# A change to a kernel

A Trainium2 kernel in raw Bass. Each change is traced through the code before it is run; then its result is given, and at the end why.

## The inputs

From the reference program:

~~~python
kernel_name = 'mk_hybrid_d1_jaxref_r8_f8b460'
~~~

The reference program's inputs, by name, type and shape:

~~~text
L0_attn_a_x: float32 [4, 1024, 128]
L0_attn_a_Wqkv: float32 [128, 384]
L0_attn_a_bqkv: float32 [384]
L0_attn_a_Wout: float32 [128, 128]
L0_attn_a_bout: float32 [128]
L0_attn_b_W_qkv: float32 [128, 384]
L0_attn_b_b_qkv: float32 [384]
L0_attn_b_W_out: float32 [128, 128]
L0_attn_b_b_out: float32 [128]
L0_ffn_w_gate: int32 [384, 128]
L0_ffn_w_up: int32 [384, 128]
L0_ffn_w_down: int32 [128, 384]
~~~

## The kernel

This version passes the check below. Parts that the changes do not touch are left out, as marked.

~~~python
from contextlib import ExitStack
import concourse.bass as bass
from concourse import mybir
from concourse.alu_op_type import AluOpType as ALU
ACT = mybir.ActivationFunctionType
F32 = mybir.dt.float32
BF16 = mybir.dt.bfloat16
F32R = mybir.dt.float32r
I32 = mybir.dt.int32
AX_X = mybir.AxisListType.X
P = 128
B, S, E, H = 4, 1024, 128, 16
HD = E // H
HIDDEN = 384
FB = HIDDEN // P
EPS = 1e-5
DEQUANT = 1.0 / 127.0
SCORE_SCALE = float(HD) ** -0.5
MASKED = -1.0e30
LOWEST = -3.0e38
TILES = B * S // P
CHUNK = 512
TPC = CHUNK // P
CHUNKS = B * S // CHUNK
KB = S // P
HG = 4
GROUPS = H // HG
WINDOWS = B * GROUPS
PARTS = 2
PD = PARTS * HD
TILE_ROWS = 64
PAIRS = HG // 2
GUARD_ROW = 2 * PD
SHIFT_PARTS = 2
SHIFT_ROW = TILE_ROWS - SHIFT_PARTS
JOB_ROWS = SHIFT_ROW
SCORE_ROWS = TILE_ROWS
VH = HD + 1
VW = KB * HG * VH
VPAD = 32 - VH
BUFS = 3
PROBS = 6
PROB_STEPS = PROBS // 2
SEM_DMA = 16
class Plan:
    def __init__(self, causal, heads, unit_ring, job_ring, alternate, order, jobs_ahead, sums_behind, project_at):
        self.causal, self.heads, self.unit_ring, self.job_ring = causal, heads, unit_ring, job_ring
        self.project_at = project_at
# ... lines 49 to 59 left out
        for f in range(2):
            for qb in range(TPC):
                width = (TPC * f + qb + 1) * P if causal else S
                tiles = [(c, kh) for r in range(PAIRS) for kh in range(2) for c in (2 * r, 2 * r + 1)] if alternate \
                    else [(c, kh) for c in range(HG) for kh in range(2)]
                for c, kh in tiles:
                    w = min(width - kh * CHUNK, CHUNK)
                    if w > 0:
                        stream.append((f, c, qb, kh, w, causal and kh * CHUNK + w == width))
        self.last_of_half = [[x for x in stream if x[0] == f][-1] for f in range(2)]
        units = [(s, h) for s in range(n) for h in heads]
        assert order.count("j") == len(stream) and order.count("s") == len(units) and order.count("p") == n
        ends = {"H": ("shift", 0, 1), "h": ("shift", 1, 0), "N": ("norm", 0, 0), "n": ("norm", -1, 1)}
        self.walk = []
        jobs = taken = 0
        last_unit = {}
        for turn in range(-1, WINDOWS + 1):
            j, u, k = jobs_ahead, 0, -sums_behind
            for letter in order:
                if letter == "j":
                    w, x = turn + j // len(stream), stream[j % len(stream)]
                    j += 1
                    if 0 <= w < WINDOWS:
                        self.walk.append(("job", w, jobs, x))
                        jobs += 1
                elif letter == "s":
                    w, x = turn, units[u]
                    u += 1
                    if 0 <= w < WINDOWS:
                        self.walk.append(("scores", w, taken, x))
                        last_unit[w, x[0]] = taken
                        taken += 1
                elif letter == "p":
                    w, x = turn + k // n, k % n
                    k += 1
                    if 0 <= w < WINDOWS:
                        self.walk.append(("sums", w, last_unit[w, x], x))
                else:
                    kind, dw, f = ends[letter]
                    if 0 <= turn + dw < WINDOWS:
                        self.walk.append((kind, turn + dw, taken, f))
                        taken += 1
        self.jobs_all, self.units_all = jobs, taken
    def bank(self, unit):
        return unit % self.unit_ring * len(self.heads[0])
    def ends_half(self, job):
        return job in self.last_of_half
PAIR_UNITS, HEAD_UNITS = ((0, 1), (2, 3)), ((0,), (1,), (2,), (3,))
PLANS = [Plan(causal=False, heads=HEAD_UNITS, unit_ring=3, job_ring=4, alternate=False,
              order="jsjjsspjssjsjpjsjsjnsjjsspjssjsjpjsjsjsjjsspjssjsjpHjsjsjsjjsspjssjsjpjsjsjsjjsspjssjsjpjsjsjNsjjsspjssjsjpjsjsjsjjsspjssjsjphjsjsjsjjsspjssjsjpjsjs",
              jobs_ahead=48, sums_behind=2, project_at=(9, 11, 14)),
         Plan(causal=True, heads=PAIR_UNITS, unit_ring=2, job_ring=3, alternate=True,
              order="sjjsjpjsjsjpjjjHsjjsjpjsjjspjjsjsjsjjnjjspjsjsjjpjsjjsjpjjsjsjpjjsjNjjsphjjspjjjspjjspjs",
              jobs_ahead=44, sums_behind=1, project_at=(4, 6, 10))]
def transformer_pair_kernel(nc, x_in, wqkv_a, bqkv_a, wout_a, bout_a, wqkv_b, bqkv_b, wout_b, bout_b,
                            w_gate, w_up, w_down, out):
    x_tiles = x_in.rearrange("b (t p) e -> p (b t) e", p=P)
    out_tiles = out.rearrange("b (t p) e -> p (b t) e", p=P)
    STORES = 2 * PARTS * SEM_DMA
    LOADS = 2 * 7 * SEM_DMA
    q_parts = nc.dram_tensor("q_parts", [WINDOWS, HG, PD, S], F32, kind="Internal").ap()
    k_parts = nc.dram_tensor("k_parts", [WINDOWS, HG, PD, S], F32, kind="Internal").ap()
    with ExitStack() as ctx:
        def sb(name, shape, dt):
            return ctx.enter_context(nc.sbuf_tensor(name, shape, dt))
        def sem(name):
            return ctx.enter_context(nc.semaphore(name))
        psum = ctx.enter_context(nc.psum_tensor("psum", [P, 8, CHUNK], F32))
# ... lines 128 to 130 left out
        stats = sb("stats", [P, 3, TPC, 6], F32)
        moments = sb("moments", [P, 3, 6, TPC], F32)
        power = sb("power", [P, TILES], F32)
        xn = sb("xn", [P, 2, TPC, E], F32)
# ... lines 135 to 138 left out
        parts = sb("parts", [P, 2, PARTS, 2, CHUNK], F32)
        v = sb("v", [P, WINDOWS * VW + VPAD], F32)
        qop = sb("qop", [P, BUFS, 2, PAIRS, CHUNK], F32)
        kop = sb("kop", [P, BUFS, PAIRS, S], F32)
        probs = sb("probs", [P, PROBS, 2, CHUNK], F32)
        junk = sb("junk", [P, 4, CHUNK], BF16)
        maxima = sb("maxima", [P, 2, HG, TPC, 2], F32)
        negmax = sb("negmax", [P, 2, HG * TPC], F32)
        zeros = sb("zeros", [P, HG * TPC], F32)
        shift = sb("shift", [P, 2, 2, SHIFT_PARTS, PAIRS, TPC], BF16)
        shift_rows = sb("shift_rows", [SHIFT_PARTS * HG * TPC, 2, P], F32)
        sums = sb("sums", [P, 2, CHUNK], F32)
        att_raw = sb("att_raw", [P, 2, TPC, HG, VH], F32)
        rden = sb("rden", [P, 2, TPC, HG], F32)
        att = sb("att", [P, WINDOWS, KB, HG * HD], F32)
        ot = sb("ot", [P, TPC, E], F32)
        ot_t = sb("ot_t", [P, CHUNK], F32)
# ... lines 156 to 210 left out
        sums_ready = sem("sums_ready")
        rden_ready = sem("rden_ready")
        att_ready = sem("att_ready")
        ot_ready = sem("ot_ready")
        ot_psum = sem("ot_psum")
# ... lines 216 to 224 left out
        def wait(eng, s, value):
            if isinstance(value, int) and value <= 0:
                return
            eng.wait_ge(s, value)
        def pipeline(eng, body, first=0):
            for n in range(first, CHUNKS):
                body(n, n % 2, n)
        def stages(layer, m):
            return m + 2 < CHUNKS, 0 <= m + 1 < CHUNKS, m >= 0, m >= 0 and layer == 0
        block = ctx.enter_context(nc.Block())
        @block.sync
        def _(sp):
            def load_x(c, loaded):
                sp.dma_start(x[:, c * TPC:(c + 1) * TPC, :], x_tiles[:, c * TPC:(c + 1) * TPC, :]).then_inc(loaded, SEM_DMA)
# ... lines 239 to 251 left out
            def store_parts(layer, i, half):
                n = layer * CHUNKS + i * 2 + half
                cols, sequence = slice(half * CHUNK, (half + 1) * CHUNK), bass.ds(i, 1)
                q_dst = q_parts.rearrange("(b g) h (i d) t -> b i (g h) d t", g=GROUPS, d=HD)
                k_dst = k_parts.rearrange("(b g) h (i d) t -> b i (g h) d t", g=GROUPS, d=HD)
                for k, ready in enumerate((part1_ready, part2_ready)):
                    sp.wait_ge(ready, n + 1)
                    sp.dma_start(q_dst[sequence, k, :, :, cols].rearrange("o h d t -> (o h) d t"),
                                 parts[:, half, k, 0, :]).then_inc(parts_stored[half], SEM_DMA)
                    sp.dma_start(k_dst[sequence, k, :, :, cols].rearrange("o h d t -> (o h) d t"),
                                 parts[:, half, k, 1, :]).then_inc(parts_stored[half], SEM_DMA)
            def load_operands(w, buf):
                q_heads = q_parts[bass.ds(w, 1)].rearrange("o (r i) d t -> i d (o r) t", i=2)
                k_heads = k_parts[bass.ds(w, 1)].rearrange("o (r i) d t -> i d (o r) t", i=2)
                for i in range(2):
                    base = TILE_ROWS * i
                    for f in range(2):
                        for row in (base, base + PD):
                            sp.dma_start(qop[row:row + PD, buf, f],
                                         q_heads[i, :, :, f * CHUNK:(f + 1) * CHUNK]).then_inc(operands_loaded[buf], SEM_DMA)
                    for row, part in ((base, slice(0, PD)), (base + PD, slice(HD, PD)), (base + PD + HD, slice(0, HD))):
                        sp.dma_start(kop[row:row + part.stop - part.start, buf], k_heads[i, part]).then_inc(operands_loaded[buf], SEM_DMA)
            for layer, plan in enumerate(PLANS):
# ... lines 275 to 279 left out
                if layer == 0:
                    sp.wait_ge(ones_ready, 2)
                    sp.wait_ge(operands_zeroed, 2)
                load_operands(0, 0)
                for i in range(B // 2, B):
                    for half in range(2):
                        store_parts(layer, i, half)
                for p in range(2):
                    sp.wait_ge(parts_stored[p], (layer + 1) * B * STORES)
                load_operands(1, 1)
                unit_base = layer * PLANS[0].units_all
                sums_base = layer * WINDOWS * PLANS[0].n
                def shift_to_operand(f, buf, unit):
                    sp.wait_ge(probs_ready, unit + 1)
                    for i in range(2):
                        row, half = TILE_ROWS * i + SHIFT_ROW, SHIFT_PARTS * PAIRS * TPC
                        dst = qop[row:row + SHIFT_PARTS, buf, f]
                        sp.dma_start(dst, shift_rows[half * i:half * (i + 1), f, :]).then_inc(shift_loaded[f], SEM_DMA)
                for kind, w, number, f in plan.walk:
                    if kind == "shift":
                        shift_to_operand(f, w % BUFS, unit_base + number)
                        if f == 1 and w + 2 < WINDOWS:
                            wait(sp, sums_done, sums_base + w * plan.n)
                            load_operands(w + 2, (w + 2) % BUFS)
            for c in range(CHUNKS):
                sp.wait_ge(x_new, CHUNKS + c + 1)
                sp.dma_start(out_tiles[:, c * TPC:(c + 1) * TPC, :], x[:, c * TPC:(c + 1) * TPC, :]).then_inc(stored, SEM_DMA)
            sp.wait_ge(stored, CHUNKS * SEM_DMA)
        @block.gpsimd
        def _(pool):
            nc.gpsimd.memset(zeros[:], 0.0).then_inc(zeroed, 1)
            nc.gpsimd.memset(ident[:], 0.0).then_inc(zeroed, 1)
            nc.gpsimd.memset(mask[:], 0.0).then_inc(zeroed, 1)
            nc.gpsimd.memset(key_mask[:], 0.0).then_inc(zeroed, 1)
            nc.gpsimd.memset(half_ident[:], 0.0).then_inc(zeroed, 1)
            nc.gpsimd.memset(ones[:], 1.0)
            nc.gpsimd.memset(power[:], -0.5)
            pool.wait_ge(zeroed, 5)
            nc.gpsimd.affine_select(out=ident[:], in_=ident[:], compare_op=ALU.not_equal, fill=1.0, base=0,
                                    pattern=[[-1, P]], channel_multiplier=1).then_inc(zeroed, 1)
            nc.gpsimd.affine_select(out=mask[:, CHUNK - P:], in_=mask[:, CHUNK - P:], compare_op=ALU.is_ge, fill=MASKED, base=0,
                                    pattern=[[-1, P]], channel_multiplier=1).then_inc(zeroed, 1)
            pool.wait_ge(zeroed, 7)
            for i in range(2):
                rows = slice(TILE_ROWS * i, TILE_ROWS * (i + 1))
                nc.gpsimd.affine_select(out=key_mask[rows], in_=key_mask[rows], compare_op=ALU.is_ge, fill=MASKED, base=0,
                                        pattern=[[TILE_ROWS, 2], [-1, P]], channel_multiplier=1).then_inc(zeroed, 1)
                pool.wait_ge(zeroed, 8 + 2 * i)
                nc.gpsimd.affine_select(out=half_ident[rows], in_=half_ident[rows], compare_op=ALU.not_equal, fill=1.0, base=0,
                                        pattern=[[-1, TILE_ROWS]], channel_multiplier=1).then_inc(zeroed, 1)
                pool.wait_ge(zeroed, 9 + 2 * i)
            nc.gpsimd.tensor_copy(ident_bf[:], ident[:]).then_inc(consts_ready, 1)
            def inverse_deviation(k, mo, count):
                pool.wait_ge(var_ready[k], count)
                nc.gpsimd.tensor_tensor(mo[:, 1], mo[:, 5], power[:, 0:mo.shape[-1]], ALU.pow).then_inc(rstd_ready[k], 1)
            inverse_deviation(2, first_moments[:, :, 0:TPC], 1)
            nc.gpsimd.memset(v[:], 1.0).then_inc(v_set, 1)
            inverse_deviation(2, first_moments[:, :, TPC:2 * TPC], 2)
            pool.wait_ge(rstd_ready[2], 2)
            for i in range(2):
                row = TILE_ROWS * i + GUARD_ROW
                nc.gpsimd.memset(kop[row:row + SCORE_ROWS - GUARD_ROW], 1.0).then_inc(ones_ready, 1)
                pool.wait_ge(ones_ready, i + 1)
            inverse_deviation(2, first_moments[:, :, 2 * TPC:], 3)
            for layer, plan in enumerate(PLANS):
                pool.wait_ge(v_ready, (layer + 1) * CHUNKS)
                half_base = layer * 2 * WINDOWS
                def split_shift(w, f):
                    half = half_base + 2 * w + f
                    pool.wait_ge(negmax_ready, half + 1)
                    whole = negmax[:, f, :].rearrange("p (r i t) -> p i r t", r=PAIRS, i=2)
                    nothing = zeros[:].rearrange("p (r i t) -> p i r t", r=PAIRS, i=2)
                    nc.gpsimd.tensor_tensor(shift[:, f, :, 0], whole, nothing, ALU.add).then_inc(shift_begun, 1)
                    pool.wait_ge(shift_begun, half + 1)
                    nc.gpsimd.tensor_tensor(shift[:, f, :, 1], whole, shift[:, f, :, 0], ALU.subtract).then_inc(shift_ready, 1)
                for kind, w, number, f in plan.walk:
                    if kind == "shift":
                        split_shift(w, f)
                        if (w, f) == (0, 1):
                            pool.wait_ge(xn_ready[0], (layer + 1) * CHUNKS)
                            nc.gpsimd.tensor_tensor(x[:], x[:], bvo[:, layer, 1:2, :].broadcast_to([P, TILES, E]), ALU.add).then_inc(x_biased, 1)
                inverse_deviation(1, moments[:, 2], layer * CHUNKS + 1)
                def middle(n, buf, m):
                    out_stage, _, _, qkv_stage = stages(layer, m)
                    g = layer * CHUNKS + n
                    if qkv_stage:
                        inverse_deviation(0, moments[:, buf], g + 1)
                    if out_stage:
                        inverse_deviation(1, moments[:, 2], g + 3)
                pipeline(pool, middle, -1)
        @block.scalar
        def _(act):
            act.wait_ge(zeroed, 1)
            for i in range(2):
                rows = slice(TILE_ROWS * i + GUARD_ROW, TILE_ROWS * i + SCORE_ROWS)
                nc.scalar.copy(qop[rows].rearrange("p u f r t -> p (u f r t)").bitcast(F32R),
                               zeros[rows, 0:1].broadcast_to([SCORE_ROWS - GUARD_ROW, BUFS * PAIRS * S])).then_inc(operands_zeroed, 1)
            act.wait_ge(setup_psum, 1)
            nc.scalar.copy(bqk[:].rearrange("p l t -> p (l t)"), psum[:, 6, 0:4])
            nc.scalar.copy(bvo[:].rearrange("p l t e -> p (l t e)"), psum[:, 7, :]).then_inc(setup_ready, 1)
            def copy_xt(g, buf, bank):
                act.wait_ge(xt_psum[0], g + 1)
                wait(act, qkv_psum, 3 * (g - 1))
                nc.scalar.copy(xt[:, buf, :], psum[:, bank, :]).then_inc(xt_ready[0], 1)
            def take_qk(layer, g, buf, banks):
                for t in range(2):
                    act.wait_ge(qkv_psum, 3 * g + t + 1)
                    if t == 0:
                        wait(act, part2_ready, g - 1)
                    nc.scalar.activation(qk[:, buf, t, :], psum[:, banks + t, :], ACT.Identity,
                                         bias=bqk[:, layer, t:t + 1]).then_inc(qk_ready, 1)
                act.wait_ge(qk_ready, 2 * (g + 1))
                wait(act, parts_stored[buf], (g - buf) * (STORES // 2))
                nc.scalar.copy(parts[:, buf, 0].bitcast(F32R), qk[:, buf]).then_inc(part1_ready, 1)
            copy_xt(0, 0, 0)
            def first_chunk(n, buf, m):
                if m + 1 < CHUNKS:
                    copy_xt(n + 1, 1 - buf, 1 - buf)
                take_qk(0, n, buf, 2 + 3 * buf)
            pipeline(act, first_chunk)
            for layer, plan in enumerate(PLANS):
                unit_base = layer * PLANS[0].units_all
                sums_base = layer * WINDOWS * PLANS[0].n
                half_base = layer * 2 * WINDOWS
                def exp_unit(w, number, s, heads):
                    f, j, c0 = plan.steps[s]
                    bank, step = plan.bank(number), w * plan.n + s
                    slot = (2 * step + heads[0] // 2) % PROBS
                    act.wait_ge(scores_ready, unit_base + number + 1)
                    if heads[0] == 0 and step >= PROB_STEPS:
                        act.wait_ge(sums_done, sums_base + step + 1 - PROB_STEPS)
                    nc.scalar.activation(probs[:, slot, heads[0] % 2:heads[-1] % 2 + 1, c0:], psum[:, bank:bank + len(heads), c0:],
                                         ACT.Exp, scale=SCORE_SCALE).then_inc(probs_ready, 1)
                def copy_sums(w, f):
                    act.wait_ge(sums_done, sums_base + w * plan.n + plan.half_end[f] + 1)
                    nc.scalar.copy(sums[:, f, :], psum[:, 7, :]).then_inc(sums_ready, 1)
                def copy_unit(w, kind, f, number):
                    bank = plan.bank(number)
                    act.wait_ge(scores_ready, unit_base + number + 1)
                    if kind == "shift":
                        rows = SHIFT_PARTS * HG * TPC
                        nc.scalar.copy(shift_rows[:, f, :], psum[0:rows, bank, 0:P // 2].bitcast(BF16)).then_inc(probs_ready, 1)
                    else:
                        act.wait_ge(att_ready, half_base + 2 * w + f + 1)
                        src = psum[:, bank, :].rearrange("p (t h m) -> p t h m", t=TPC, h=HG)[:, :, :, 0:VH]
                        nc.scalar.copy(att_raw[:, f], src).then_inc(probs_ready, 1)
                def gather_heads(n, buf):
                    g = layer * CHUNKS + n
                    wait(act, ot_psum, g)
                    windows_of = bass.ds((n - buf) * (GROUPS // 2), GROUPS) if not isinstance(n, int) else \
                        slice(n // 2 * GROUPS, (n // 2 + 1) * GROUPS)
                    src = att[:, windows_of, TPC * buf:TPC * (buf + 1), :].rearrange("p g t e -> p t g e")
                    nc.scalar.copy(ot[:].rearrange("p t (g e) -> p t g e", g=GROUPS), src).then_inc(ot_ready, 1)
                def copy_ot(n, bank):
                    g = layer * CHUNKS + n
                    act.wait_ge(ot_psum, g + 1)
                    wait(act, oproj_psum, g)
                    nc.scalar.copy(ot_t[:], psum[:, bank, :]).then_inc(ot_t_ready, 1)
                def copy_ffn_xt(n, bank):
                    g = layer * CHUNKS + n
                    act.wait_ge(xt_psum[1], g + 1)
                    wait(act, gate_up_psum, 2 * FB * g)
                    nc.scalar.copy(ffn_xt[:], psum[:, bank, :]).then_inc(xt_ready[1], 1)
                def early_chunk(i):
                    if i == plan.project_at[0] - 1:
                        act.wait_ge(att_ready, half_base + 2 * GROUPS + 2)
                        gather_heads(0, 0)
                    if i == plan.project_at[0]:
                        copy_ot(0, 4)
                    if i == plan.project_at[2]:
                        copy_ffn_xt(0, 4)
                        gather_heads(1, 1)
                if layer == 0:
                    for k in range(3):
                        act.wait_ge(setup_psum, 2 + k)
                        nc.scalar.copy(wffn[:, k].rearrange("p c d -> p (c d)"), psum[:, k, 0:HIDDEN]).then_inc(setup_ready, 1)
                for kind, w, number, what in plan.walk:
                    if kind == "scores":
                        s, heads = what
                        exp_unit(w, number, s, heads)
                        if w == WINDOWS - 1 and heads == plan.heads[-1]:
                            early_chunk(s)
                    elif kind == "sums" and what in plan.half_end:
                        copy_sums(w, plan.half_end.index(what))
                    elif kind in ("shift", "norm"):
                        copy_unit(w, kind, what, number)
                def silu(g, buf, c):
                    act.wait_ge(gate_up_psum, 2 * FB * g + 2 * c + 1)
                    if c == 0:
                        wait(act, down_psum, g)
                    nc.scalar.activation(hid[:, c, :], psum[:, 2 + 2 * (c % 2), :], ACT.Silu).then_inc(silu_ready, 1)
                def middle(n, buf, m):
                    out_stage, ffn_stage, _, qkv_stage = stages(layer, m)
                    g = layer * CHUNKS + n
                    if out_stage:
                        if m == 0:
                            act.wait_ge(att_ready, half_base + 2 * WINDOWS + 2)
                        if m >= 0:
                            gather_heads(n + 2, buf)
                        copy_ot(n + 2, 0)
                    if ffn_stage:
                        silu(g + 1, buf, 0)
                        silu(g + 1, buf, 1)
                        silu(g + 1, buf, 2)
                    if qkv_stage:
                        copy_xt(g + CHUNKS, buf, 1)
                        take_qk(1, g + CHUNKS, buf, 4)
                    if out_stage:
                        copy_ffn_xt(n + 2, 0)
                pipeline(act, middle, -1)
        @block.vector
        def _(dve):
            dve.sem_inc(att_ready, 2)
            def row_moments(k, st, mo, first_tile, tiles, count):
                for t in range(tiles):
                    ins = nc.vector.bn_stats(st[:, t, :], x[:, bass.ds(first_tile + t, 1), :].rearrange("p o e -> p (o e)"))
                ins.then_inc(moment_steps[k], 1)
                s = st.rearrange("p t s -> p s t")
                dve.wait_ge(moment_steps[k], 3 * count + 1)
                nc.vector.tensor_tensor(mo[:, 2], s[:, 1], s[:, 4], ALU.add)
                nc.vector.tensor_tensor(mo[:, 3], s[:, 1], s[:, 4], ALU.subtract)
                nc.vector.tensor_tensor(mo[:, 4], s[:, 2], s[:, 5], ALU.add).then_inc(moment_steps[k], 1)
                dve.wait_ge(moment_steps[k], 3 * count + 2)
                nc.vector.tensor_scalar(mo[:, 0], mo[:, 2], 0.5, None, ALU.mult)
                nc.vector.tensor_scalar(mo[:, 4], mo[:, 4], 1.0 / E, EPS, ALU.mult, ALU.add)
                nc.vector.scalar_tensor_tensor(out=mo[:, 3], in0=mo[:, 3], scalar=0.25, in1=mo[:, 3],
                                               op0=ALU.mult, op1=ALU.mult).then_inc(moment_steps[k], 1)
                dve.wait_ge(moment_steps[k], 3 * count + 3)
                nc.vector.tensor_tensor(mo[:, 5], mo[:, 3], mo[:, 4], ALU.add).then_inc(var_ready[k], 1)
            def normalise(k, n, mo, column, out, before):
                wait(dve, xt_psum[k], before)
                for t in range(TPC):
                    ins = nc.vector.tensor_scalar(out[:, t, :], x[:, bass.ds(n * TPC + t, 1), :].rearrange("p o e -> p (o e)"),
                                                  mo[:, 0, bass.ds(column + t, 1)], mo[:, 1, bass.ds(column + t, 1)],
                                                  ALU.subtract, ALU.mult)
                ins.then_inc(xn_ready[k], 1)
            def add_to_x(n, bank, done):
                tiles = bass.ds(n * TPC, TPC)
                nc.vector.tensor_tensor(x[:, tiles, :], psum[:, bank, :].rearrange("p (t e) -> p t e", e=E), x[:, tiles, :],
                                        ALU.add).then_inc(done, 1)
            def split_chunk(layer, n, buf, v_bank):
                g = layer * CHUNKS + n
                dve.wait_ge(qkv_psum, 3 * (g + 1))
                bv = bvo[:, layer, 0, :].rearrange("p (g c d) -> p g c d", g=GROUPS, d=HD)
                vb = v[:, bass.ds((n - buf) * (GROUPS * VW // 2), GROUPS * VW)].rearrange("p (g k c d) -> p g k c d", g=GROUPS, k=KB, d=VH)
                for t in range(TPC):
                    src = psum[:, v_bank, t * P:(t + 1) * P].rearrange("p (g c d) -> p g c d", g=GROUPS, d=HD)
                    ins = nc.vector.tensor_tensor(vb[:, :, TPC * buf + t, :, 0:HD], src, bv, ALU.add)
                ins.then_inc(v_ready, 1)
                dve.wait_ge(part1_ready, g + 1)
                wait(dve, parts_stored[buf], (g - buf) * (STORES // 2))
                nc.vector.tensor_tensor(parts[:, buf, 1], qk[:, buf], parts[:, buf, 0], ALU.subtract).then_inc(part2_ready, 1)
            def order_columns(l):
                for dst, src in ((wqkv[:, l], wqkv_raw[:, l]), (bias_row[0:1, l, 0:3], bias_raw[:, l])):
                    ins = nc.vector.tensor_copy(dst.rearrange("p t (h d) -> p t h d", d=HD),
                                                src.rearrange("p (h t d) -> p t h d", t=3, d=HD))
                ins.then_inc(wqkv_ready, 1)
            def first_row_moments(n, chunks, count):
                tiles = slice(n * TPC, (n + chunks) * TPC)
                row_moments(2, first_stats[:, tiles], first_moments[:, :, tiles], n * TPC, chunks * TPC, count)
# ... lines 540 to 555 left out
            def first_chunk(n, buf, m):
                if m + 2 < CHUNKS:
                    normalise(0, n + 2, first_moments, (n + 2) * TPC, xn[:, buf], n + 1)
                split_chunk(0, n, buf, 4 + 3 * buf)
            pipeline(dve, first_chunk)
            dve.wait_ge(other_weights_loaded, 5 * SEM_DMA)
            nc.vector.tensor_scalar(wflt, wint, DEQUANT, None, ALU.mult).then_inc(wflt_ready, 1)
            for layer, plan in enumerate(PLANS):
                job_base = layer * PLANS[0].jobs_all
                unit_base = layer * PLANS[0].units_all
                half_base = layer * 2 * WINDOWS
                def run_job(job, number):
                    f, c, qb, kh, width, diagonal = job
                    slot = number % plan.job_ring
                    src, dst = psum[:, plan.job_bank + slot, 0:width], maxima[:, f, c, qb, kh:kh + 1]
                    dve.wait_ge(ring_full, job_base + number + 1)
                    if diagonal:
                        dve.sem_inc(begun, 1)
                        nc.vector.tensor_tensor_reduce(out=junk[:, slot, 0:width], in0=src, in1=mask[:, CHUNK - width:], scale=1.0,
                                                       scalar=LOWEST, op0=ALU.add, op1=ALU.max, accum_out=dst).then_inc(ring_free, 1)
                    else:
                        nc.vector.tensor_reduce(dst, src, AX_X, ALU.max).then_inc(ring_free, 1)
                def negate_max(f, index):
                    dve.wait_ge(ring_free, index)
                    src = maxima[:, f, :, :, 0:1] if plan.causal and f == 0 else maxima[:, f]
                    nc.vector.tensor_reduce(negmax[:, f, :].rearrange("p (h t) -> p h t", h=HG), src, AX_X, ALU.max,
                                            negate=True).then_inc(negmax_ready, 1)
                def invert_denominators(w, f, unit):
                    dve.wait_ge(probs_ready, unit + 1)
                    nc.vector.reciprocal(rden[:, f], att_raw[:, f, :, :, HD]).then_inc(rden_ready, 1)
                def scale_sums(w, f):
                    dve.wait_ge(rden_ready, half_base + 2 * w + f + 1)
                    dst = att[:, bass.ds(w, 1), TPC * f:TPC * (f + 1), :].rearrange("p o t (h d) -> p (o t) h d", h=HG)
                    nc.vector.tensor_tensor(dst, att_raw[:, f, :, :, 0:HD],
                                            rden[:, f].rearrange("p t (h o) -> p t h o", o=1).broadcast_to([P, TPC, HG, HD]),
                                            ALU.mult).then_inc(att_ready, 1)
                def add_projection(n):
                    g = layer * CHUNKS + n
                    dve.wait_ge(oproj_psum, g + 1)
                    add_to_x(n, 6, x_mid)
                    dve.wait_ge(x_mid, g + 1)
                    dve.sem_inc(begun, 1)
                    row_moments(1, stats[:, 2], moments[:, 2], n * TPC, TPC, g)
                def normalise_rows(n):
                    g = layer * CHUNKS + n
                    dve.wait_ge(rstd_ready[1], g + 1)
                    normalise(1, n, moments[:, 2], 0, ffn_xn, g)
                def early_chunk(i):
                    if i == plan.project_at[1]:
                        dve.wait_ge(x_biased, layer + 1)
                        add_projection(0)
                        normalise_rows(0)
                unscaled, unnegated = [], []
                for kind, w, number, what in plan.walk:
                    if kind == "job":
                        run_job(what, number)
                    if kind in ("job", "sums", "shift"):
                        for f, jobs in unnegated:
                            negate_max(f, job_base + jobs)
                        for window, f in unscaled:
                            scale_sums(window, f)
                        unscaled, unnegated = [], []
                    if kind == "job" and plan.ends_half(what):
                        unnegated.append((what[0], number + 1))
                    if kind == "norm":
                        invert_denominators(w, what, unit_base + number)
                        unscaled.append((w, what))
                    if kind == "scores" and w == WINDOWS - 1 and what[1] == plan.heads[-1]:
                        early_chunk(what[0])
                for window, f in unscaled:
                    scale_sums(window, f)
                def middle(n, buf, m):
                    out_stage, ffn_stage, residual_stage, qkv_stage = stages(layer, m)
                    g = layer * CHUNKS + n
                    if residual_stage:
                        dve.wait_ge(down_psum, g + 1)
                        add_to_x(n, 7, x_new)
                    if qkv_stage:
                        dve.wait_ge(x_new, g + 1)
                        dve.sem_inc(begun, 1)
                        row_moments(0, stats[:, buf], moments[:, buf], n * TPC, TPC, g)
                    def gate(c):
                        dve.wait_ge(silu_ready, FB * (g + 1) + c + 1)
                        dve.wait_ge(gate_up_psum, 2 * FB * (g + 1) + 2 * c + 2)
                        nc.vector.tensor_tensor(hid[:, c, :], psum[:, 3 + 2 * (c % 2), :], hid[:, c, :], ALU.mult).then_inc(hid_ready, 1)
                    if ffn_stage:
                        gate(0)
                    if qkv_stage:
                        dve.wait_ge(rstd_ready[0], g + 1)
                        normalise(0, n, moments[:, buf], 0, xn[:, buf], g + CHUNKS - 1)
                    if out_stage:
                        add_projection(n + 2)
                    if ffn_stage:
                        gate(1)
                        gate(2)
                    if out_stage:
                        normalise_rows(n + 2)
                    if qkv_stage:
                        if m == 0:
                            dve.wait_ge(sums_done, WINDOWS * PLANS[0].n)
                        split_chunk(1, n, buf, 1)
                pipeline(dve, middle, -1)
        @block.tensor
        def _(pe):
# ... lines 660 to 669 left out
            def transpose_tiles(src, bank):
                for t in range(TPC):
                    ins = nc.tensor.transpose(psum[:, bank, t * P:(t + 1) * P], src[:, t, :], ident[:])
                return ins
            def transpose_xn(g, buf, bank):
                pe.wait_ge(xn_ready[0], g + 1)
                transpose_tiles(xn[:, buf], bank).then_inc(xt_psum[0], 1)
            def qkv_products(layer, g, buf, qk_banks, v_bank):
                pe.wait_ge(xt_ready[0], g + 1)
                for t in range(2):
                    mm(psum[:, qk_banks + t, :], wqkv[:, layer, t, :], xt[:, buf, :], start=True, stop=True).then_inc(qkv_psum, 1)
                for t in range(TPC):
                    ins = mm(psum[:, v_bank, t * P:(t + 1) * P], xt[:, buf, t * P:(t + 1) * P], wqkv[:, layer, 2, :],
                             start=True, stop=True)
                ins.then_inc(qkv_psum, 1)
            transpose_xn(0, 0, 0)
            def first_chunk(n, buf, m):
                if m + 1 < CHUNKS:
                    wait(pe, xt_ready[0], n)
                    transpose_xn(n + 1, 1 - buf, 1 - buf)
                wait(pe, qk_ready, 2 * (n - 1))
                wait(pe, v_ready, n - 1)
                qkv_products(0, n, buf, 2 + 3 * buf, 4 + 3 * buf)
            pe.wait_ge(setup_ready, 1)
            pipeline(pe, first_chunk)
            def transpose_weights(k):
                for c in range(FB):
                    ins = nc.tensor.transpose(psum[:, k, c * P:(c + 1) * P], wflt[:, k, c, :], ident[:])
                ins.then_inc(setup_psum, 1)
            for layer, plan in enumerate(PLANS):
# ... lines 700 to 702 left out
                unit_base = layer * PLANS[0].units_all
                sums_base = layer * WINDOWS * PLANS[0].n
                half_base = layer * 2 * WINDOWS
                def run_job(w, job, number):
                    f, c, qb, kh, width, _ = job
                    bank, buf = plan.job_bank + number % plan.job_ring, w % BUFS
                    wait(pe, ring_free, job_base + number - plan.job_ring + 1)
                    if (f, c, qb, kh) == (0, 0, 0, 0):
                        earlier = layer * len(range(buf, WINDOWS, BUFS))
                        pe.wait_ge(operands_loaded[buf], (w // BUFS + earlier + 1) * LOADS)
                    rows, r = slice(TILE_ROWS * (c % 2), TILE_ROWS * (c % 2) + JOB_ROWS), c // 2
                    mm(psum[:, bank, 0:width], qop[rows, buf, f, r, qb * P:(qb + 1) * P].bitcast(F32R),
                       kop[rows, buf, r, kh * CHUNK:kh * CHUNK + width].bitcast(F32R), start=True, stop=True).then_inc(ring_full, 1)
                def scores(w, number, s, heads):
                    f, j, c0 = plan.steps[s]
                    bank, buf = plan.bank(number), w % BUFS
                    if s == plan.half_start[f] and heads[0] == 0:
                        pe.wait_ge(shift_loaded[f], (layer * WINDOWS + w + 1) * 2 * SEM_DMA)
                    wait(pe, probs_ready, unit_base + number - plan.unit_ring + 1)
                    diagonal = plan.causal and j * P >= f * CHUNK
                    for k, c in enumerate(heads):
                        rows = slice(TILE_ROWS * (c % 2), TILE_ROWS * (c % 2) + SCORE_ROWS)
                        ins = mm(psum[:, bank + k, c0:], kop[rows, buf, c // 2, j * P:(j + 1) * P].bitcast(F32R),
                                 qop[rows, buf, f, c // 2, c0:].bitcast(F32R),
                                 start=True, stop=not diagonal)
                    if diagonal:
                        for part in range(2):
                            at = c0 + TILE_ROWS * part
                            for k, c in enumerate(heads):
                                rows = slice(TILE_ROWS * (c % 2), TILE_ROWS * (c % 2 + 1))
                                ins = mm(psum[:, bank + k, at:at + TILE_ROWS], key_mask[rows, part, :], half_ident[rows],
                                         start=False, stop=part == 1)
                    ins.then_inc(scores_ready, 1)
                def transpose_unit(w, kind, f, number):
                    bank = plan.bank(number)
                    half = half_base + 2 * w + f
                    wait(pe, probs_ready, unit_base + number - plan.unit_ring + 1)
                    if kind == "shift":
                        pe.wait_ge(shift_ready, half + 1)
                        nc.tensor.transpose(psum[0:SHIFT_PARTS * HG * TPC, bank, 0:P // 2].bitcast(BF16),
                                            shift[:, f].rearrange("p i k r t -> p (i k r t)"), ident_bf[:]).then_inc(scores_ready, 1)
                    else:
                        pe.wait_ge(sums_ready, half + 1)
                        transpose_tiles(sums[:, f, :].rearrange("p (t q) -> p t q", t=TPC), bank).then_inc(scores_ready, 1)
                def weighted_sums(w, number, s):
                    f, j, c0 = plan.steps[s]
                    if s == plan.half_start[f]:
                        wait(pe, sums_ready, half_base + 2 * w + f)
                    pe.wait_ge(probs_ready, unit_base + number + 1)
                    for c in range(HG):
                        slot = (2 * (w * plan.n + s) + c // 2) % PROBS
                        at = w * VW + (j * HG + c) * VH
                        ins = mm(psum[32 * c:32 * c + 32, 7, c0:], v[:, at:at + 32], probs[:, slot, c % 2, c0:],
                                 start=(j == 0), stop=(s == plan.half_end[f]), tile_position=(0, 32 * c))
                    ins.then_inc(sums_done, 1)
                def transpose_ot(n, bank):
                    g = layer * CHUNKS + n
                    pe.wait_ge(ot_ready, g + 1)
                    wait(pe, xt_ready[1], g)
                    transpose_tiles(ot, bank).then_inc(ot_psum, 1)
                def project(n):
                    g = layer * CHUNKS + n
                    pe.wait_ge(ot_t_ready, g + 1)
                    wait(pe, x_mid, g)
                    for t in range(TPC):
                        ins = mm(psum[:, 6, t * P:(t + 1) * P], ot_t[:, t * P:(t + 1) * P], wout[:, layer, :], start=True, stop=True)
                    ins.then_inc(oproj_psum, 1)
                def transpose_ffn_xn(n, bank):
                    pe.wait_ge(xn_ready[1], layer * CHUNKS + n + 1)
                    transpose_tiles(ffn_xn, bank).then_inc(xt_psum[1], 1)
                def early_chunk(i):
                    if i == plan.project_at[0]:
                        pe.wait_ge(ring_free, job_base + plan.jobs_all)
                        transpose_ot(0, 4)
                    if i == plan.project_at[1]:
                        project(0)
                    if i == plan.project_at[2]:
                        transpose_ffn_xn(0, 4)
                for kind, w, number, what in plan.walk:
                    if kind == "job":
                        run_job(w, what, number)
                        if layer == 0 and number + 1 in (4, 8, 12):
                            pe.wait_ge(wflt_ready, 1)
                            transpose_weights(number // 4)
                    elif kind == "sums":
                        weighted_sums(w, number, what)
                    else:
                        if layer == 0 and number == 0:
                            pe.wait_ge(setup_ready, 4)
                        if kind == "scores":
                            scores(w, number, *what)
                            if w == WINDOWS - 1 and what[1] == plan.heads[-1]:
                                early_chunk(what[0])
                        else:
                            transpose_unit(w, kind, what, number)
                pe.wait_ge(ring_free, job_base + plan.jobs_all)
                pe.wait_ge(probs_ready, unit_base + plan.units_all)
                def middle(n, buf, m):
                    out_stage, ffn_stage, _, qkv_stage = stages(layer, m)
                    g = layer * CHUNKS + n
                    if ffn_stage:
                        pe.wait_ge(xt_ready[1], g + 2)
                    def gate_up(c):
                        wait(pe, hid_ready, FB * (g + 1) + (0 if c < 2 else 1))
                        for k in range(2):
                            mm(psum[:, 2 + 2 * (c % 2) + k, :], wffn[:, k, c, :], ffn_xt[:], start=True, stop=True).then_inc(gate_up_psum, 1)
                    def down(tiles):
                        for t in tiles:
                            for c in range(FB):
                                ins = mm(psum[:, 7, t * P:(t + 1) * P], hid[:, c, t * P:(t + 1) * P], wffn[:, 2, c, :],
                                         start=(c == 0), stop=(c == FB - 1))
                        return ins
                    if out_stage:
                        transpose_ot(n + 2, 0)
                    if ffn_stage:
                        gate_up(0)
                    if out_stage:
                        project(n + 2)
                    if ffn_stage:
                        if layer == 0:
                            wait(pe, qk_ready, 2 * (g + CHUNKS))
                        gate_up(1)
                        gate_up(2)
                    if qkv_stage:
                        wait(pe, v_ready, g + CHUNKS)
                        transpose_xn(g + CHUNKS, buf, 1)
                    if qkv_stage:
                        if ffn_stage:
                            pe.wait_ge(hid_ready, FB * (g + 1) + 2)
                        qkv_products(1, g + CHUNKS, buf, 4, 1)
                    if ffn_stage:
                        pe.wait_ge(hid_ready, FB * (g + 2))
                        wait(pe, x_new, g + 1)
                        down(range(TPC - 1))
                    if out_stage:
                        transpose_ffn_xn(n + 2, 0)
                    if ffn_stage:
                        down(range(TPC - 1, TPC)).then_inc(down_psum, 1)
                pipeline(pe, middle, -1)
                pe.wait_ge(x_new, (layer + 1) * CHUNKS)
_INS = ["L0_attn_a_x", "L0_attn_a_Wqkv", "L0_attn_a_bqkv", "L0_attn_a_Wout", "L0_attn_a_bout",
        "L0_attn_b_W_qkv", "L0_attn_b_b_qkv", "L0_attn_b_W_out", "L0_attn_b_b_out",
        "L0_ffn_w_gate", "L0_ffn_w_up", "L0_ffn_w_down"]
def kernel(**inputs):
# ... lines 847 to 851 left out
    for name in _INS:
        a = np.ascontiguousarray(inputs[name])
        arrays[f"in_{name}"] = a
        args.append(nc.dram_tensor(f"in_{name}", a.shape, mybir.dt.from_np(a.dtype), kind="ExternalInput").ap())
    out = nc.dram_tensor("out_x", (B, S, E), F32, kind="ExternalOutput").ap()
# ... lines 857 to 860 left out
~~~

## The check

Each version is built for the chip and then run in the instruction-level simulator with its race detector on. The run must end, and the outputs must be finite and agree with the reference within bounds. A version can fail by a data race, a semaphore race, a deadlock, NaN or inf, wrong values, a read of memory that it has not written, or a refusal by the build. The simulator fills memory that was never written with NaN and refuses most reads of bytes that still belong to an earlier tile. The race detector takes semaphore waits and drains, with what follows from them, as order. Queue order serves between TensorE's matmuls and transposes, except in the row-tile case below; on another engine it does not order a compute instruction's write after an earlier compute instruction's read, whatever the distance. It also counts as data races, when nothing orders them, two engines on one PSUM bank and 32-partition quadrant, reads included; two matmuls from different row tiles of one tiling mode into one bank and quadrant; and two Pool instructions in which different Q7 cores both read or both write the same 16 partitions, the cores being counted from each operand's start partition. A wait on an engine's compute instruction covers its earlier compute instructions. Most reads of SBUF or PSUM bytes last written under another tensor's name are refused, padding included.

## Change 1, to the kernel above

~~~diff
--- before.py
+++ after.py
@@ -307,6 +307,7 @@
             sp.wait_ge(stored, CHUNKS * SEM_DMA)
         @block.gpsimd
         def _(pool):
+            pool.sem_inc(att_ready, 2)
             nc.gpsimd.memset(zeros[:], 0.0).then_inc(zeroed, 1)
             nc.gpsimd.memset(ident[:], 0.0).then_inc(zeroed, 1)
             nc.gpsimd.memset(mask[:], 0.0).then_inc(zeroed, 1)
@@ -352,9 +353,23 @@
                     nc.gpsimd.tensor_tensor(shift[:, f, :, 0], whole, nothing, ALU.add).then_inc(shift_begun, 1)
                     pool.wait_ge(shift_begun, half + 1)
                     nc.gpsimd.tensor_tensor(shift[:, f, :, 1], whole, shift[:, f, :, 0], ALU.subtract).then_inc(shift_ready, 1)
+                def scale_sums(w, f):
+                    pool.wait_ge(rden_ready, half_base + 2 * w + f + 1)
+                    dst = att[:, w, TPC * f:TPC * (f + 1), :].rearrange("p t (h d) -> p t h d", h=HG)
+                    nc.gpsimd.tensor_tensor(dst, att_raw[:, f, :, :, 0:HD],
+                                            rden[:, f].rearrange("p t (h o) -> p t h o", o=1).broadcast_to([P, TPC, HG, HD]),
+                                            ALU.mult).then_inc(att_ready, 1)
+                unscaled = []
                 for kind, w, number, f in plan.walk:
+                    if kind == "norm" and f == 0 and w < WINDOWS - 1:
+                        unscaled.append(w)
+                    elif kind == "norm":
+                        scale_sums(w, f)
                     if kind == "shift":
                         split_shift(w, f)
+                        for window in unscaled:
+                            scale_sums(window, 0)
+                        unscaled = []
                         if (w, f) == (0, 1):
                             pool.wait_ge(xn_ready[0], (layer + 1) * CHUNKS)
                             nc.gpsimd.tensor_tensor(x[:], x[:], bvo[:, layer, 1:2, :].broadcast_to([P, TILES, E]), ALU.add).then_inc(x_biased, 1)
@@ -489,7 +504,6 @@
                 pipeline(act, middle, -1)
         @block.vector
         def _(dve):
-            dve.sem_inc(att_ready, 2)
             def row_moments(k, st, mo, first_tile, tiles, count):
                 for t in range(tiles):
                     ins = nc.vector.bn_stats(st[:, t, :], x[:, bass.ds(first_tile + t, 1), :].rearrange("p o e -> p (o e)"))
@@ -583,12 +597,6 @@
                 def invert_denominators(w, f, unit):
                     dve.wait_ge(probs_ready, unit + 1)
                     nc.vector.reciprocal(rden[:, f], att_raw[:, f, :, :, HD]).then_inc(rden_ready, 1)
-                def scale_sums(w, f):
-                    dve.wait_ge(rden_ready, half_base + 2 * w + f + 1)
-                    dst = att[:, bass.ds(w, 1), TPC * f:TPC * (f + 1), :].rearrange("p o t (h d) -> p (o t) h d", h=HG)
-                    nc.vector.tensor_tensor(dst, att_raw[:, f, :, :, 0:HD],
-                                            rden[:, f].rearrange("p t (h o) -> p t h o", o=1).broadcast_to([P, TPC, HG, HD]),
-                                            ALU.mult).then_inc(att_ready, 1)
                 def add_projection(n):
                     g = layer * CHUNKS + n
                     dve.wait_ge(oproj_psum, g + 1)
@@ -605,25 +613,20 @@
                         dve.wait_ge(x_biased, layer + 1)
                         add_projection(0)
                         normalise_rows(0)
-                unscaled, unnegated = [], []
+                unnegated = []
                 for kind, w, number, what in plan.walk:
                     if kind == "job":
                         run_job(what, number)
                     if kind in ("job", "sums", "shift"):
                         for f, jobs in unnegated:
                             negate_max(f, job_base + jobs)
-                        for window, f in unscaled:
-                            scale_sums(window, f)
-                        unscaled, unnegated = [], []
+                        unnegated = []
                     if kind == "job" and plan.ends_half(what):
                         unnegated.append((what[0], number + 1))
                     if kind == "norm":
                         invert_denominators(w, what, unit_base + number)
-                        unscaled.append((w, what))
                     if kind == "scores" and w == WINDOWS - 1 and what[1] == plan.heads[-1]:
                         early_chunk(what[0])
-                for window, f in unscaled:
-                    scale_sums(window, f)
                 def middle(n, buf, m):
                     out_stage, ffn_stage, residual_stage, qkv_stage = stages(layer, m)
                     g = layer * CHUNKS + n
~~~

### Trace

1. The diff, hunk by hunk.
   - Pool start: `pool.sem_inc(att_ready, 2)` is added.
   - Pool walk: a `scale_sums(w, f)` is added. It waits on `rden_ready`, reads `att_raw` and `rden`, writes `att` and increments `att_ready`. A norm with f = 0 and w < 15 is deferred to the next shift; every other norm runs where it stands.
   - Vector start: `dve.sem_inc(att_ready, 2)` is removed.
   - Vector `scale_sums`: removed, with its `rden_ready` wait.
   - Vector walk: `unscaled` and the trailing loop after the walk are removed; `negate_max` and `invert_denominators` stay.

2. The constants are WINDOWS = 4·4 = 16, CHUNKS = 8 and HG = 4. There are 32 halves per layer, with h = 2w + f and `half_base` = 32·layer.

3. Operands of the new Pool instruction. `att[:, w, 4f:4f+4, :]` is [128, 4, 32], viewed as [128, 4, 4, 8]. `att_raw[:, f, :, :, 0:HD]` is [128, 4, 4, 8], and `rden` is broadcast to the same shape. All are fp32 in SBUF with three free dimensions, starting at partition 0. The Trainium skill's PSUM page keeps GpSimd out of PSUM, and no operand is there. Every core works on its own 16 partitions, and Pool has waited for its setup instructions that start at other partitions, so the core-overlap rule is not met.

4. Does the deferral keep `att_ready` in half order? Plan 0 has n, H, N, h in a turn, that is norm(w-1,1), shift(w,1), norm(w,0), shift(w+1,0). The deferred (w,0) is emitted at shift(w+1,0), and (w,1) comes at n of the next turn. Plan 1 has H, n, N, h, and the same follows. For w = 15 there is no shift(16,0), so (15,0) runs at N. The sequence is (0,0), (0,1), (1,0) up to (15,1), so counts keep their meaning.

5. Is `att_raw[:, f]` or `rden[:, f]` overwritten while Pool still reads it? ACT's copy for half h+2 waits `att_ready >= half_base + h + 3`. With the 2 from `sem_inc` this means h + 1 scalings are done, half h included. The reciprocal of half h+2 waits on that copy through `probs_ready`. Both overwrites come after Pool's read.

6. Is `att` of layer 1 written before ACT's layer 0 gathers finish? Pool waits `rden_ready` 33 or more, set after a DVE reciprocal that waited on a layer 1 `probs_ready` from ACT. That increment covers ACT's earlier gathers, so the write is ordered.

7. What goes with the removed DVE wait? It ordered only earlier DVE instructions. `maxima[:, f]` is read by `negate_max` and rewritten at least 16 jobs later. In between, `run_job` waits `ring_full`, and PE's job waited `ring_free` of a DVE job 3 or 4 back, which stands after that `negate_max`. The overwrite of `maxima` stays ordered.

8. The added waits now stand in Pool's queue ahead of whatever follows the walk. Pool's line after the walk is `inverse_deviation(1, moments[:, 2], layer * CHUNKS + 1)`, which waits `var_ready[1] >= 1` and increments `rstd_ready[1]`. Does anything inside another engine's walk need that increment?
   - DVE's `early_chunk(i)` at `i == plan.project_at[1]` (11 in plan 0) runs `add_projection(0)` and `normalise_rows(0)`.
   - `normalise_rows` has `dve.wait_ge(rstd_ready[1], g + 1)`, with g = 0 in layer 0, so it waits for 1.
   - It is called under `kind == "scores" and w == WINDOWS - 1`, inside DVE's walk, at turn 15, step 11.

9. Where does Pool stand by then? The last walk entries that Pool acts on are these:
   - shift(15,1), at H of turn 15;
   - norm(15,0), at N of turn 15, an immediate `scale_sums(15, 0)` that waits `rden_ready >= 31`;
   - norm(15,1), at n of turn 16 since `ends["n"]` has dw = -1, an immediate `scale_sums(15, 1)` that waits `rden_ready >= 32`.

   Only after the last of these does Pool reach `inverse_deviation(1, ...)`.

10. Who gives `rden_ready` its 32nd increment? DVE does, in `invert_denominators(15, 1, ...)`, at norm(15,1) of turn 16. In DVE's own walk this follows all scores entries of turn 15, and so the early chunk at step 11. DVE cannot reach it until `normalise_rows(0)` has passed.

11. The cycle: DVE waits `rstd_ready[1] >= 1`. Pool would set it after its walk, but its walk ends with a wait for `rden_ready >= 32`. DVE would set that after the blocked wait. Before the change Pool's walk acted only on shifts, the last being shift(15,1), whose `negmax_ready` comes from jobs of window 15 well ahead of step 11. Pool was then free to run the inverse deviation during DVE's early chunk.

12. Could another increment of `rstd_ready[1]` come sooner? The printed Pool block is whole, and its earlier calls use k = 2. The k = 0 and further k = 1 calls come in `middle`, after the walk. The printed DVE lines only wait on it. Lines 540 to 555 of the vector block are left out, but an early increment there would let `normalise` read `mo[:, 1]` before Pool writes it. Nothing printed suggests one.

13. Could DVE skip the early chunk? PE and ACT run the parts that lead to it at steps 8 to 11, and `gather_heads(0, 0)` waits `att_ready >= 10`, the first eight scalings, long since done. So `project(0)` completes, `oproj_psum` arrives, DVE runs `row_moments`, and `var_ready[1]` becomes 1. Pool has not reached its wait on it. DVE then stops on `rstd_ready[1]`.

14. Weighing: buffers and counts hold under the new ownership, and no earlier race was found. The circular wait at the end of layer 0's attention walk does not depend on timing, since both engines take their waits in program order. The forecast is that the run stops there, with DVE and Pool waiting on each other.

Verdict before the run: it deadlocks (chance of passing: 3 in 100).

### Result

The version deadlocked.

~~~text
DeadlockException: Deadlock detected!
simulate(): machine quiescent with 59 timeline(s) still parked — deadlock:
  core 0 I-1102: parked on SemWait { wait: SyncWait { sync_type: semaphore, id: 152, ant_name: Some("rden_ready"), wait_mode: sem_ge_imm, wait_value: Some(32), wait_reg: None }, receive_overhead_ns: 35 }
  core 0 I-16670: parked on SemWait { wait: SyncWait { sync_type: semaphore, id: 124, ant_name: Some("xn_ready1"), wait_mode: sem_ge_imm, wait_value: Some(1), wait_reg: None }, receive_overhead_ns: 29 }
[cut]
~~~

## Trying a fix

Step 11's cycle: Pool's `rden_ready` 32 is `scale_sums(15, 1)`; `xn_ready1` 1 is PE's `transpose_ffn_xn(0, 4)` behind DVE's stopped `normalise_rows(0)`, whose own line is cut. The inverse deviation must precede both scalings of window 15: plan 1 reaches step 6 before N.

~~~diff
--- before.py
+++ after.py
@@ -365,4 +365,6 @@
                         unscaled.append(w)
                     elif kind == "norm":
+                        if f == 0:
+                            inverse_deviation(1, moments[:, 2], layer * CHUNKS + 1)
                         scale_sums(w, f)
                     if kind == "shift":
@@ -374,5 +376,4 @@
                             pool.wait_ge(xn_ready[0], (layer + 1) * CHUNKS)
                             nc.gpsimd.tensor_tensor(x[:], x[:], bvo[:, layer, 1:2, :].broadcast_to([P, TILES, E]), ALU.add).then_inc(x_biased, 1)
-                inverse_deviation(1, moments[:, 2], layer * CHUNKS + 1)
                 def middle(n, buf, m):
                     out_stage, _, _, qkv_stage = stages(layer, m)
~~~

Pool now serves `rstd_ready[1]` before waiting for `rden_ready` 31 and 32 in layer 0, or 63 and 64 in layer 1. The new risk is withholding `att_ready` of (15,0), but the copy for (15,1) needs only the scalings through (14,1), and the early gather needs eight. In plan 1, n with (14,1) stands before step 6, so that wait is met. Counts are unchanged; a race hidden by the deadlock remains possible. Chance of passing: 88 in 100.

The patched version passed the check.

The pass confirms that an early inverse deviation breaks the cycle in both layers and that no race was hidden behind it; the patched version was not run on a chip. It cures the fault. "must precede both scalings of window 15" is too strong for plan 0, where norm(15,0) stands before step 11. There the patch holds that scaling back behind `var_ready[1]`, an order that plan 0 does not need.

## Why change 1 failed

The rule comes from the code: waits on one engine are met in program order, so an increment behind an unmet wait cannot be given. In the starting kernel Pool's walk acted only on shifts, so it reached the inverse deviation in time. The Trainium skill's page on hangs lists unsatisfiable semaphore waits as a cause, so a chip would hang too (not run).

The trace in hindsight. The forecast was right, with the right cause, found in steps 8 to 11. Recounted: norm(15,0) waits 31 and norm(15,1) waits 32; `gather_heads(0, 0)` waits 10, which is 2 plus eight scalings; in the causal plan the f = 0 half has 16 jobs, so the 16 of step 7 holds. Step 12 rested on left-out lines 540 to 555, and the deadlock settles that no early increment freed DVE. The ordering of `att`, `att_raw` and `rden` in steps 4 to 6 was not reached to the end in the failing run; the patched version, which keeps those scalings on Pool, ran without a race report in the simulator.

To carry over. When work with a wait moves to another engine's queue, list what that engine issues after it, and check whether the engine that must satisfy the wait needs any of those later increments first, directly or through another engine.
